# A change to a kernel

A Trainium2 kernel in raw Bass. Each change is traced through the code before it is run; then its result is given, and at the end why.

## The inputs

From the reference program:

~~~python
kernel_name = 'mk_flamingo_gated_d1_seqx_r4_7e499d'
~~~

The reference program's inputs, by name, type and shape:

~~~text
x: float32 [16, 128, 512]
ctx_2048: float32 [16, 128, 512]
g_xattn: float32 [1]
g_ffn: float32 [1]
L0_xattn_gamma: float32 []
L0_ffn_down_w: float32 [512, 256]
L0_ffn_down_b: float32 [256]
L0_ffn_up_w: float32 [256, 512]
L0_ffn_up_b: float32 [512]
L0_ffn_router_w: float32 [512, 8]
L0_ffn_router_b: float32 [8]
L0_ffn_shared_w1: float32 [256, 256]
L0_ffn_shared_b1: float32 [256]
L0_ffn_shared_w2: float32 [256, 256]
L0_ffn_shared_b2: float32 [256]
L0_ffn_core_w: float32 [512, 512]
L0_ffn_core_b: float32 [512]
L0_ffn_e0_w1: float32 [256, 256]
L0_ffn_e0_b1: float32 [256]
L0_ffn_e0_w2: float32 [256, 256]
L0_ffn_e0_b2: float32 [256]
L0_ffn_e1_w1: float32 [256, 512]
L0_ffn_e1_b1: float32 [512]
L0_ffn_e1_w2: float32 [512, 256]
L0_ffn_e1_b2: float32 [256]
L0_ffn_e2_w1: float32 [256, 768]
L0_ffn_e2_b1: float32 [768]
L0_ffn_e2_w2: float32 [768, 256]
L0_ffn_e2_b2: float32 [256]
L0_ffn_e3_w1: float32 [256, 1024]
L0_ffn_e3_b1: float32 [1024]
L0_ffn_e3_w2: float32 [1024, 256]
L0_ffn_e3_b2: float32 [256]
L0_ffn_e4_w1: float32 [256, 256]
L0_ffn_e4_b1: float32 [256]
L0_ffn_e4_w2: float32 [256, 256]
L0_ffn_e4_b2: float32 [256]
L0_ffn_e5_w1: float32 [256, 512]
L0_ffn_e5_b1: float32 [512]
L0_ffn_e5_w2: float32 [512, 256]
L0_ffn_e5_b2: float32 [256]
L0_ffn_e6_w1: float32 [256, 768]
L0_ffn_e6_b1: float32 [768]
L0_ffn_e6_w2: float32 [768, 256]
L0_ffn_e6_b2: float32 [256]
L0_ffn_e7_w1: float32 [256, 1024]
L0_ffn_e7_b1: float32 [1024]
L0_ffn_e7_w2: float32 [1024, 256]
L0_ffn_e7_b2: float32 [256]
~~~

## The kernel

This version passes the check below. Parts that the changes do not touch are left out, as marked.

~~~python
from contextlib import ExitStack
import numpy as np
import concourse.bass as bass
from concourse import mybir
F32 = mybir.dt.float32
F16 = mybir.dt.float16
U32 = mybir.dt.uint32
I32 = mybir.dt.int32
ALU = mybir.AluOpType
ACT = mybir.ActivationFunctionType
AX = mybir.AxisListType
P = 128
B, D, L = 16, 128, 512
NH, DH = 8, 16
QUADS = NH // 2
LB = L // P
SCALE = DH ** -0.5
EPS = 1e-5
HID = [256, 512, 768, 1024, 256, 512, 768, 1024]
E = len(HID)
LAT = 256
NT = sum(HID) // P
COST_LAMBDA = 1e-7
TILES = [h // P for h in HID] + [LAT // P]
FIRST = [sum(TILES[:e]) for e in range(E + 1)]
NTS = sum(TILES)
C_W1 = 0
C_W2 = C_W1 + NTS * LAT
C_DOWN = C_W2 + NTS * LAT
C_CORE = C_DOWN + LB * LAT
C_UP = C_CORE + LB * L
NCOL = C_UP + 2 * L
WCH = NCOL // B
R_ZERO = 127
R_MAX = 127
K_ID, K_M1, K_M2, K_ME, K_MO, K_PH, K_IOTA, K_COST, K_E = 0, 128, 256, 384, 385, 386, 388, 396, 428
NCONST = 460
G4 = 4
NG = B // G4
BLK = 256
ROWS = B * D
REGION = ROWS + BLK
DUMP = E * REGION
HALVES = [1 if t <= 4 else 2 for t in TILES[:E]]
HBASE = [sum(HALVES[:e]) for e in range(E)]
NJ = (2 * ROWS // BLK + E - 1) * 2 - HALVES.count(1)
# ... lines 47 to 49 left out
    def __init__(self, sem, step=1):
        self.sem, self.step, self.value, self.at = sem, step, 0, {}
    def plan(self, *key, n=1):
        self.value += self.step * n
        self.at[key] = self.value
class Clock:
    def __init__(self, eng, period, setup, apart=False):
        self.eng, self.turn, self.period, self.setup = eng, None, period, setup
        self.apart = apart
    def wait(self, tally, *key, apart=False):
        if key not in tally.at:
            assert self.turn is None and key[0] < 0
            return
        v = tally.at[key]
        if self.turn is not None:
            later = (key[0] + self.period,) + key[1:]
            v = v + self.turn * (tally.at[later] - v)
            if apart or self.apart:
                v = self.eng.to_reg(v)
                self.eng.wait_ge(self.setup.sem, self.setup.value)
        self.eng.wait_ge(tally.sem, v)
    def index(self, n):
        return n if self.turn is None else n + self.turn * self.period
def pack(inputs):
# ... lines 74 to 79 left out
    rest = [kt(g(n)).reshape(P, -1) for n in ("down_w", "core_w", "up_w")]
# ... lines 81 to 87 left out
    b2[E] = f(g("shared_b2"))
    rw = np.zeros((P, LB, 32), np.float32)
    rw[:, :, :E] = kt(g("router_w"))
    return wall, bcol, b2, rw
def half_columns(b1):
    cols = []
    for e in range(E):
        for s in range(HALVES[e]):
            both = np.zeros((P, 8), np.float32)
            n = min(4, TILES[e] - 4 * s)
            both[:, :n] = b1[e][:, 4 * s:4 * s + n]
            both[:, 4:4 + n] = 1
            cols.append(both)
    return cols
def constants():
# ... lines 103 to 107 left out
    c[E, K_M2 + E] = 0.1
    even = (np.arange(P) % 32) < DH
    c[:, K_ME], c[:, K_MO] = even, ~even
    c[:, K_PH] = -0.5
    c[:, K_IOTA:K_IOTA + E] = np.arange(E)
    c[:, K_COST:K_COST + 4 * E] = np.tile(np.float32(COST_LAMBDA) * np.array([2 * LAT * h for h in HID], np.float32), 4)
# ... lines 114 to 120 left out
    packed = [e + 8 * (HALVES[e] - 1) + 16 * HBASE[e] + 256 * FIRST[e] for e in range(E)]
    d[:, K2_PACK:K2_PACK + E] = np.diff([0] + packed)
    return c
def program(nc, x, ctx_kv, gx, gf, gamma, wall, bcol, b2, rw, rb, upb, coreb, const, ones, out):
    x1s = nc.dram_tensor("x1_rows", [B, P, L], F32, kind="Internal").ap()
    us = nc.dram_tensor("u_rows", [B, P, L], F32, kind="Internal").ap()
    sq = nc.dram_tensor("q_scratch", [B, 2, P, L], F16, kind="Internal").ap()
    sk = nc.dram_tensor("k_scratch", [B, 2, P, L], F16, kind="Internal").ap()
    sd = nc.dram_tensor("den_scratch", [B, 2, NH, L], F32, kind="Internal").ap()
    with ExitStack() as whole:
        ps = lambda n, s, c: c.enter_context(nc.psum_tensor(n, s, F32))
        sb = lambda n, s, d=F32, c=whole: c.enter_context(nc.sbuf_tensor(n, s, d))
        sem = lambda n: whole.enter_context(nc.semaphore(n))
        keep = {
            "cst": sb("cst", [P, NCONST]), "whi": sb("whi", [P, NCOL], F16), "wlo": sb("wlo", [P, NCOL], F16),
            "gate": sb("gate", [P, 6]),
            "X": sb("X", [P, G4, L]), "XA": sb("XA", [P, G4, L]), "u": sb("u", [P, G4, L]),
        }
        with ExitStack() as c:
            parts_a, ends = attention(nc, c, keep, sb, ps, sem, x, ctx_kv, gx, gf, gamma, wall, const, ones, x1s, us, sq, sk, sd)
        with ExitStack() as c:
            parts_b = ffn(nc, c, keep, sb, ps, sem, ends, x1s, us, bcol, b2, rw, rb, upb, coreb, const, out)
            block = c.enter_context(nc.Block())
            def both(name):
                def run(eng):
                    tail, rest = parts_b[name](eng)
                    parts_a[name](eng, tail)
                    rest()
                return run
            block.sync(both("sync"))
            block.tensor(both("tensor"))
            block.scalar(both("scalar"))
            block.vector(both("vector"))
            block.gpsimd(both("gpsimd"))
def attention(nc, c, keep, sb, ps, sem, x, ctx_kv, gx, gf, gamma, wall, const, ones, x1s, us, sq, sk, sd):
    cst, whi, wlo, gate = keep["cst"], keep["whi"], keep["wlo"], keep["gate"]
    ident = cst[:, K_ID:K_ID + P]
    A = lambda n, s, d=F32: sb(n, s, d, c)
    X, XA, u = keep["X"], keep["XA"], keep["u"]
    xt = [X[:, i, :] for i in range(2)]
    ct = [X[:, 2 + i, :] for i in range(2)]
    wst = [v[:, :, :].rearrange("p t q -> p (t q)")[:, 0:WCH] for v in (XA, u)]
    stacks = lambda i: [A(f"{n}{i}", [P, 2, QUADS, L], F16) for n in ("QS", "KS")] + [A(f"VT{i}", [P, LB, 2, QUADS, 32])]
    pair = [stacks(0)]
    qhl = [A(f"qhl{i}", [P, 2, L], F16) for i in range(2)]
    khl = [A(f"khl{i}", [P, 2, L], F16) for i in range(2)]
    qf, stats = A("qf", [P, L]), A("stats", [P, 6])
    pair.append(stacks(1))
    QS, KS, VT = zip(*pair)
    mx = A("mx", [P, 32])
    mrow = A("mrow", [16, P], F16)
    Pb = [A(f"P{i}", [P, L]) for i in range(8)]
    mv = [A(f"mv{i}", [P, 2]) for i in range(2)]
    ln = [A(f"ln{i}", [P, 4]) for i in range(2)]
    U = [A(f"U{g}", [P, L]) for g in range(2)]
    tn = A("tn", [P, L])
    cme = A("cme", [P, 2])
    dc, rc = A("dc", [P, NH * L // P]), A("rc", [P, NH * L // P])
    rd = A("rd", [P, L])
    ao = [A(f"ao{i}", [P, L]) for i in range(2)]
    xr, statx, mvx, lnx = A("xr", [P, L]), A("statx", [P, 6]), A("mvx", [P, 2]), A("lnx", [P, 4])
    nat = [ps(f"nat{i}", [P, 2, L], c) for i in range(2)]
    ring = [ps(f"ring{i}", [P, L], c) for i in range(3)]
    pv = ps("pv", [P, L], c)
    T = lambda n, step=1: Tally(sem(n), step)
    t_cst, t_gates, t_one, t_vt, t_gate = T("a_cst", 16), T("a_gates", 16), T("a_ones", 16), T("a_vt"), T("a_gate")
    t_set = [T(f"a_set{i}") for i in range(2)]
    t_x, t_c, t_wl = ([T(f"{n}_in{i}", 16) for i in range(2)] for n in ("x", "ctx", "w"))
    t_sq, t_sk = T("q_out", 16), T("k_out", 16)
    t_stk = [T(f"stack_in{g}", 16) for g in range(2)]
    t_m = [T(f"max_row_in{g}", 16) for g in range(2)]
    t_ds, t_dc, t_rs, t_rb = T("den_out", 16), T("den_in", 16), T("recip_out", 16), T("recip_in", 16)
    t_st, t_xr, t_us = T("x1_out", 16), T("x_again", 16), T("u_out", 16)
    t_nat, t_ring, t_pv = T("pe_nat"), T("pe_ring"), T("pe_pv")
    t_use, t_ev = T("act_ring"), T("act_evac")
    t_max, t_dve, t_pool = T("dve_max"), T("dve_small"), T("pool")
    t_cst.plan("all")
    STEPS, BEHIND = 8, 7
    def pe_jobs(w):
        jobs = []
        for s in range(STEPS):
            t, n = divmod(STEPS * w + s - BEHIND, STEPS)
            for half in range(2):
                if 0 <= t < B:
                    jobs.append(("st", t, n, half))
                if w < B:
                    jobs.append(("nat", w, 2 * s + half))
            if 0 <= t < B:
                jobs.append(("st", t, n, 2))
            before, m = divmod(STEPS * w + s - BEHIND - 1, STEPS)
            if 0 <= before < B:
                jobs.append(("pv", before, m))
            if 0 <= t < B:
                jobs.append(("st", t, n, 3))
            if s == 0 and 1 <= w <= B:
                jobs.append(("m", w - 1, 1))
            if s == 1 and w < B:
                jobs += [("vt", w, 0), ("vt", w, 1)]
            if s == 4 and w < B:
                jobs.append(("m", w, 0))
        return jobs
    WINDOWS = range(B + 2)
    ring_keys = []
    for w in WINDOWS:
        for kind, *key in pe_jobs(w):
            if kind == "nat":
                t_nat.plan(*key); t_max.plan(*key)
            elif kind == "pv":
                t_pv.plan(*key)
                if key[1] % 4 == 3:
                    t_ev.plan(key[0], key[1] // 4)
            else:
                k = (key[0], kind, *key[1:])
                ring_keys.append(k)
                t_ring.plan(*k); t_use.plan(*k)
    place = {k: n for n, k in enumerate(ring_keys)}
    def dve_small(w):
        return ([(w + 1, "stats"), (w + 1, "aggr")] if w + 1 < B else []) + \
               ([(w - 3, "xstats"), (w - 3, "xaggr")] if w >= 3 else []) + \
               ([(w - 2, "recip")] if 2 <= w < B + 2 else [])
    def pool_jobs(w):
        jobs = []
        if 2 <= w < B + 2:
            jobs += [(w - 2, n) for n in ("na", "nb", "num")]
        if w + 1 < B:
            keys, queries = ("kh", "kl"), ("negm", "veps", "rstd", "rs", "qf", "qh", "ql")
            jobs += [(w + 1, n) for n in (queries + keys if w < 0 else keys + queries)]
        if w >= 3:
            jobs += [(w - 3, n) for n in ("xnegm", "xveps", "xrstd", "u")]
        if 0 <= w < B:
            jobs += [(w, "whi"), (w, "wlo")]
        if 2 <= w < B + 2:
            jobs += [(w - 2, "att"), (w - 2, "x1")]
        return jobs
    for w in range(-1, B + 3):
        for k in dve_small(w):
            t_dve.plan(*k)
        for k in pool_jobs(w):
            t_pool.plan(*k)
        if w + 1 < B:
            for t_ in (t_x[(w + 1) % 2], t_c[(w + 1) % 2], t_sq, t_sk):
                t_.plan(w + 1)
            for g in range(2):
                t_stk[g].plan(w + 1, n=6)
        if 0 <= w < B:
            t_wl[w % 2].plan(w)
            for g in range(2):
                t_m[g].plan(w)
        if 2 <= w < B + 2:
            t_ds.plan(w - 2, n=2)
            t_rb.plan(w - 2)
            for t_ in (t_dc, t_rs, t_xr):
                t_.plan(w - 2)
        if w >= 3:
            t_us.plan(w - 3)
            t_st.plan(w - 3)
    assert (B - 1,) in t_st.at and (B - 1,) in t_us.at
    def over_windows(eng, body, tail, apart=False):
        ck = Clock(eng, 2, t_cst, apart)
        for w in range(-1, 4):
            body(ck, w)
        with eng.Fori(0, (B - 6) // 2) as turn:
            ck.turn = turn
            body(ck, 4)
            body(ck, 5)
        ck.turn = None
        for w in range(B - 2, B + 2):
            tail.get(w, lambda: None)()
            body(ck, w)
    late = {}
    def sync(sp, tail):
        def stack(ck, b, g, side):
            scr, dst, parts, stored = ((sq, QS[b % 2], (0, 1, 0), t_sq), (sk, KS[b % 2], (0, 0, 1), t_sk))[side]
            ck.wait(stored, b)
            ck.wait(t_ring, b - 2, "st", 4 * g + 3, 3)
            if b < 2:
                sp.wait_ge(t_set[b].sem, 2)
            for n, part in enumerate(parts):
                src = scr[ck.index(b), part].rearrange("(j g d) q -> g d j q", g=2, d=DH)[g]
                sp.dma_start(dst[DH * n:DH * n + DH, g, :, :], src).then_inc(t_stk[g].sem, 16)
        def row_of_ones(i):
            sp.wait_ge(t_set[i].sem, 2)
            sp.dma_start(KS[i][R_MAX:R_MAX + 1, :, :, :].rearrange("o g j q -> o (g j q)"), ones).then_inc(t_one.sem, 16)
        def load_x(ck, b):
            ck.wait(t_pool, b - 2, "qf")
            sp.dma_start(xt[b % 2], x[ck.index(b)]).then_inc(t_x[b % 2].sem, 16)
        def load_ctx(ck, b):
            ck.wait(t_pool, b - 2, "kl")
            ck.wait(t_ring, b - 2, "vt", 1)
            sp.dma_start(ct[b % 2], ctx_kv[ck.index(b)]).then_inc(t_c[b % 2].sem, 16)
        def load_weights(ck, n):
            ck.wait(t_pool, n - 2, "wlo")
            sp.dma_start(wst[n % 2], wall[:, bass.ds(ck.index(n) * WCH, WCH)]).then_inc(t_wl[n % 2].sem, 16)
        def body(ck, w):
            b, t, s = w + 1, w - 2, w - 3
            if w < 0:
                load_x(ck, 0)
                sp.dma_start(cst[:, :], const[:, 0:NCONST]).then_inc(t_cst.sem, 16)
                load_ctx(ck, 0)
                for dst, src in ((gate[:, 0:1], gx.partition_broadcast(P)),
                                 (gate[:, 1:2], gf.partition_broadcast(P)), (gate[:, 2:3], gamma.partition_broadcast(P))):
                    sp.dma_start(dst, src).then_inc(t_gates.sem, 16)
                load_x(ck, 1)
                load_ctx(ck, 1)
# ... lines 325 to 327 left out
            if t >= 0:
                ck.wait(t_ev, t, 1)
                for g in range(2):
                    r = DH * (1 - g)
                    sp.dma_start(sd[ck.index(t), 0].rearrange("(j g) q -> g j q", g=2)[g], U[g][r:P:32, :]).then_inc(t_ds.sem, 16)
            if 0 <= w < B - 1:
                load_weights(ck, w + 1)
            if t >= 0:
                ck.wait(t_ds, t)
                ck.wait(t_dve, t - 1, "recip")
                sp.dma_start(dc[:, :], sd[ck.index(t), 0].rearrange("h (s q) -> (h s) q", s=P // NH)).then_inc(t_dc.sem, 16)
            if 0 <= w < B - 2:
                load_ctx(ck, w + 2)
            if b < B:
                for side in ((0, 1) if w < 0 else (1, 0)):
                    scr, parts, t_, last = ((sq, qhl, t_sq, "ql"), (sk, khl, t_sk, "kl"))[side]
                    ck.wait(t_pool, b, last)
                    if side == 0 and t >= 0:
                        ck.wait(t_dve, t, "recip")
                        sp.dma_start(sd[ck.index(t), 1].rearrange("h (s q) -> (h s) q", s=P // NH), rc[:, :]).then_inc(t_rs.sem, 16)
                    sp.dma_start(scr[ck.index(b)].rearrange("t p q -> p t q"), parts[b % 2][:, :, :]).then_inc(t_.sem, 16)
                if w < 0:
                    stack(ck, b, 0, 0)
                    stack(ck, b, 0, 1)
            if b >= B and t >= 0:
                ck.wait(t_dve, t, "recip")
                sp.dma_start(sd[ck.index(t), 1].rearrange("h (s q) -> (h s) q", s=P // NH), rc[:, :]).then_inc(t_rs.sem, 16)
            if t >= 0:
                ck.wait(t_rs, t)
                ck.wait(t_pool, t - 1, "att")
                sp.dma_start(rd[:, :], sd[ck.index(t), 1].unsqueeze(1).broadcast_to([NH, DH, L])).then_inc(t_rb.sem, 16)
            if s >= 0:
                ck.wait(t_pool, s, "x1")
                sp.dma_start(x1s[ck.index(s)], ao[s % 2][:, :]).then_inc(t_st.sem, 16)
                ck.wait(t_pool, s, "u")
                sp.dma_start(us[ck.index(s)], xr[:, :]).then_inc(t_us.sem, 16)
                tail.get((w, "loads"), lambda: None)()
            if 0 <= w and b < B:
                stack(ck, b, 0, 1)
                stack(ck, b, 0, 0)
            if t >= 0:
                ck.wait(t_us, t - 1)
                sp.dma_start(xr[:, :], x[ck.index(t)]).then_inc(t_xr.sem, 16)
            if b < B:
                stack(ck, b, 1, 1)
# ... lines 373 to 376 left out
        def last_x1():
            sp.wait_ge(t_pool.sem, t_pool.at[B - 1, "x1"])
            sp.dma_start(x1s[B - 1], ao[(B - 1) % 2][:, :]).then_inc(t_st.sem, 16)
        def last_u():
            sp.wait_ge(t_pool.sem, t_pool.at[B - 1, "u"])
            sp.dma_start(us[B - 1], xr[:, :]).then_inc(t_us.sem, 16)
        late["sync"] = last_x1, last_u
        over_windows(sp, body, tail, apart=True)
    def tensor(pe, tail):
        pe.wait_ge(t_cst.sem, 16)
        def ring_free(ck, key):
            n = place[key] - 3
            if n >= 0:
                ck.wait(t_use, *ring_keys[n])
        def body(ck, w):
            if w < 0:
                return
            for kind, b, *rest in pe_jobs(w):
                i = b % 2
                if kind == "nat":
                    k, = rest
                    g, j = k // 8, k % 8 // 2
                    if k % 8 == 0:
                        ck.wait(t_stk[g], b)
                    ck.wait(t_max, *((b, k - 2) if k >= 2 else (b - 1, k + 14)))
                    for h in range(2):
                        q0 = (2 * (k % 2) + h) * P
                        m = pe.matmul(nat[k % 2][:, h, :], QS[i][0:R_ZERO, g, j, q0:q0 + P], KS[i][0:R_ZERO, g, j, :],
                                      start=True, stop=True)
                    m.then_inc(t_nat.sem, 1)
                elif kind == "st":
                    s, j = rest
                    g, lb = s // 4, s % 4
                    if lb == 0 and j == 0:
                        ck.wait(t_m[g], b)
                        if b == 0 and g == 0:
                            pe.wait_ge(t_one.sem, 16 * 2)
                    key = (b, "st", s, j)
                    ring_free(ck, key)
                    pe.matmul(ring[place[key] % 3][:, :], KS[i][0:R_MAX + 1, g, j, lb * P:lb * P + P],
                              QS[i][0:R_MAX + 1, g, j, :], start=True, stop=True).then_inc(t_ring.sem, 1)
                elif kind == "pv":
                    s, = rest
                    g, lb = s // 4, s % 4
                    if s == 0:
                        ck.wait(t_use, b, "vt", 1)
                    if lb == 0:
                        ck.wait(t_ev, *((b, 0) if g else (b - 1, 1)))
                    ck.wait(t_use, b, "st", s, 3)
                    for j in range(QUADS):
                        m = pe.matmul(pv[32 * j:32 * j + 32, :], VT[i][:, lb, g, j, :], Pb[4 * (s % 2) + j][:, :],
                                      start=(lb == 0), stop=(lb == 3))
                    m.then_inc(t_pv.sem, 1)
                elif kind == "m":
                    g, = rest
                    key = (b, "m", g)
                    ck.wait(t_max, b, 8 * g + 7)
                    ring_free(ck, key)
                    pe.transpose(ring[place[key] % 3][0:16, 0:P], mx[:, 16 * g:16 * g + 16], ident).then_inc(t_ring.sem, 1)
                else:
                    a, = rest
                    key = (b, "vt", a)
                    if a == 0:
                        ck.wait(t_c[b % 2], b)
                    ring_free(ck, key)
                    for n in range(2):
                        lb = 2 * a + n
                        m = pe.transpose(ring[place[key] % 3][:, n * P:n * P + P], ct[i][:, lb * P:lb * P + P], ident)
                    m.then_inc(t_ring.sem, 1)
        over_windows(pe, body, tail)
    def scalar(act, tail):
        act.wait_ge(t_gates.sem, 16 * 3)
        act.activation(gate[:, 3:5], gate[:, 0:2], ACT.Tanh).then_inc(t_gate.sem, 1)
        act.wait_ge(t_vt.sem, 2)
        def max_row(ck, b, g):
            ck.wait(t_use, b, "m", g)
            act.dma_start(QS[b % 2][R_MAX:R_MAX + 1, g, :, :].rearrange("o j q -> o (j q)").rearrange("o (r p) -> o r p", p=P),
                          mrow[:, :]).then_inc(t_m[g].sem, 16)
        def value_sums(ck, b, s):
            ck.wait(t_pv, b, s)
            ck.wait(t_pool, b - 1, "nb")
            ck.wait(t_ds, b - 1)
            act.copy(U[s // 4][:, :], pv[:, :]).then_inc(t_ev.sem, 1)
        def body(ck, w):
            if w < 0:
                return
            row = sums = None
            for kind, b, *rest in pe_jobs(w):
                i = b % 2
                if kind == "nat":
                    continue
                if kind == "pv":
                    s, = rest
                    if s % 4 == 3:
                        sums = b, s
                    continue
                key = (b, kind, *rest)
                bank = ring[place[key] % 3]
                ck.wait(t_ring, *key)
                if kind == "st":
                    s, j = rest
                    if j == 0:
                        ck.wait(t_pv, *((b, s - 2) if s >= 2 else (b - 1, s + 6)))
                    act.activation(Pb[4 * (s % 2) + j][:, :], bank[:, :], ACT.Exp).then_inc(t_use.sem, 1)
                    if row:
                        max_row(ck, *row)
                        row = None
                    if sums:
                        value_sums(ck, *sums)
                        sums = None
                elif kind == "m":
                    g, = rest
                    if g == 1:
                        ck.wait(t_m[0], b)
                    else:
                        ck.wait(t_m[1], b - 1)
                    act.mul(mrow[:, :], bank[0:16, 0:P], -1.0).then_inc(t_use.sem, 1)
                    row = b, g
                    if w == 0:
                        max_row(ck, *row)
                        row = None
                else:
                    a, = rest
                    src = bank[:, 0:2 * P].rearrange("p (l j g d) -> p l g j d", l=2, g=2, d=DH)
                    for g in range(2):
                        m = act.copy(VT[i][:, 2 * a:2 * a + 2, g, :, DH * g:DH * g + DH], src[:, :, g, :, :])
                    m.then_inc(t_use.sem, 1)
            if row:
                max_row(ck, *row)
            if sums:
                value_sums(ck, *sums)
        over_windows(act, body, tail)
    def vector(dve, tail):
        dve.memset(KS[0][:, :, :, :], 0.0).then_inc(t_set[0].sem, 1)
        PLACED = {1: ("stats",), 2: ("aggr",), 4: ("xstats",), 5: ("xaggr",), 7: ("recip",)}
        def small(ck, b, what):
            i = b % 2
            if what == "stats":
                ck.wait(t_x[b % 2], b)
                dve.bn_stats(stats[:, :], xt[i]).then_inc(t_dve.sem, 1)
            elif what == "aggr":
                ck.wait(t_dve, b, "stats", apart=True)
                dve.bn_aggr(mv[i][:, :], stats[:, :]).then_inc(t_dve.sem, 1)
            elif what == "xstats":
                ck.wait(t_pool, b, "x1")
                dve.bn_stats(statx[:, :], ao[i][:, :]).then_inc(t_dve.sem, 1)
            elif what == "xaggr":
                ck.wait(t_dve, b, "xstats", apart=True)
                ck.wait(t_pool, b - 1, "xveps", apart=True)
                dve.bn_aggr(mvx[:, :], statx[:, :]).then_inc(t_dve.sem, 1)
            else:
                ck.wait(t_dc, b)
                ck.wait(t_rs, b - 1)
                dve.reciprocal(rc[:, :], dc[:, :]).then_inc(t_dve.sem, 1)
        def body(ck, w):
            todo = dve_small(w)
            if w < 0:
                small(ck, *todo.pop(0))
                small(ck, *todo.pop(0))
                dve.memset(QS[0][:, :, :, :], 0.0).then_inc(t_set[0].sem, 1)
            if 0 <= w < B:
                for k in range(16):
                    ck.wait(t_nat, w, k)
                    dve.tensor_reduce(mx[:, 2 * k:2 * k + 2], nat[k % 2][:, :, :], AX.X, ALU.max).then_inc(t_max.sem, 1)
                    if todo and (todo[0][1] in PLACED.get(k, ())):
                        small(ck, *todo.pop(0))
            for job in todo:
                small(ck, *job)
            if w < 0:
                dve.memset(KS[1][:, :, :, :], 0.0).then_inc(t_set[1].sem, 1)
                dve.memset(QS[1][:, :, :, :], 0.0).then_inc(t_set[1].sem, 1)
        def last_stats():
            for what in ("xstats", "xaggr"):
                small(Clock(dve, 2, t_cst), B - 1, what)
        late["vector"] = last_stats
        over_windows(dve, body, tail)
    def gpsimd(pool, tail):
        for i in range(2):
            pool.memset(VT[i][:, :, :, :, :], 1.0).then_inc(t_vt.sem, 1)
        pool.wait_ge(t_cst.sem, 16)
        def job(ck, b, what):
# ... lines 558 to 560 left out
            if what == "na":
                ck.wait(t_ev, b, 1)
                ck.wait(t_pool, b - 1, "att")
                done(pool.tensor_scalar(tn[:, :], U[0][:, :], cme[:, 0:1], 1.0, ALU.mult, ALU.mult))
# ... lines 565 to 603 left out
            elif what == "qh":
                ck.wait(t_pool, b, "qf")
                ck.wait(t_sq, b - 2)
                done(pool.tensor_scalar(qhl[i][:, 0, :], qf[:, :], 1.0, 1.0, ALU.mult, ALU.mult))
            elif what == "ql":
                ck.wait(t_pool, b, "qh")
                done(pool.tensor_tensor(qhl[i][:, 1, :], qf[:, :], qhl[i][:, 0, :], ALU.subtract))
            elif what == "kh":
                ck.wait(t_c[b % 2], b)
                ck.wait(t_sk, b - 2)
                done(pool.tensor_scalar(khl[i][:, 0, :], ct[i], 1.0, 1.0, ALU.mult, ALU.mult))
            elif what == "kl":
# ... lines 616 to 624 left out
        def body(ck, w):
            for k in pool_jobs(w):
                tail.get(k, lambda: None)()
                job(ck, *k)
            if w < 0:
                pool.wait_ge(t_gate.sem, 1)
                pool.tensor_tensor(gate[:, 5:6], gate[:, 3:4], gate[:, 2:3], ALU.mult).then_inc(t_gate.sem, 1)
                pool.wait_ge(t_gate.sem, 2)
                pool.tensor_scalar(cme[:, 0:2], cst[:, K_ME:K_ME + 2], gate[:, 5:6], None, ALU.mult).then_inc(t_gate.sem, 1)
                pool.wait_ge(t_gate.sem, 3)
        def last_norm():
            for what in ("xnegm", "xveps", "xrstd", "u"):
                job(Clock(pool, 2, t_cst), B - 1, what)
        late["gpsimd"] = last_norm
        over_windows(pool, body, tail, apart=True)
    def free_stacks(eng):
        eng.wait_ge(t_ring.sem, t_ring.at[B - 2, "st", 7, 3])
    def free_scores(eng):
        eng.wait_ge(t_ring.sem, t_ring.at[B - 1, "st", 7, 3])
    def free_early(eng):
        eng.wait_ge(t_ring.sem, t_ring.at[B - 2, "st", 7, 3])
        eng.wait_ge(t_pv.sem, t_pv.at[B - 2, 7])
        eng.wait_ge(t_sq.sem, t_sq.value)
        eng.wait_ge(t_sk.sem, t_sk.value)
    def free_products(eng):
        eng.wait_ge(t_pv.sem, t_pv.value)
        eng.wait_ge(t_use.sem, t_use.value)
        eng.wait_ge(t_ev.sem, t_ev.value)
    def free_hosts(eng):
        eng.wait_ge(t_pool.sem, t_pool.at[B - 2, "wlo"])
        eng.wait_ge(t_ring.sem, t_ring.at[B - 1, "vt", 1])
    def free_weights(eng):
        eng.wait_ge(t_pool.sem, t_pool.at[B - 1, "wlo"])
    def free_last(eng):
        eng.wait_ge(t_st.sem, t_st.value)
        eng.wait_ge(t_us.sem, t_us.value)
    def free_all(eng):
        eng.wait_ge(t_st.sem, t_st.value)
    def stored(eng, b):
        eng.wait_ge(t_st.sem, t_st.at[b,])
        eng.wait_ge(t_us.sem, t_us.at[b,])
    def scores_read(eng):
        eng.wait_ge(t_max.sem, t_max.value)
    return ({"sync": sync, "tensor": tensor, "scalar": scalar, "vector": vector, "gpsimd": gpsimd},
            {"stacks": free_stacks, "early": free_early, "products": free_products, "hosts": free_hosts, "weights": free_weights, "all": free_all, "last": free_last,
             "stored": stored, "scores": scores_read, "scores_done": free_scores, "late": late})
def ffn(nc, c, keep, sb, ps, sem, ends, x1s, us, bcol, b2, rw, rb, upb, coreb, const, out):
    cst, whi, wlo, gate = keep["cst"], keep["whi"], keep["wlo"], keep["gate"]
    ident = cst[:, K_ID:K_ID + P]
    A = lambda n, s, d=F32: sb(n, s, d, c)
    X, XA, u = keep["X"], keep["XA"], keep["u"]
    gsc = nc.dram_tensor("g_rows", [DUMP + BLK, 2 * LAT], F16, kind="Internal").ap()
    ysc = nc.dram_tensor("y_rows", [NJ * BLK, LAT], F32, kind="Internal").ap()
    xbs = nc.dram_tensor("xb_rows", [B, P, L], F32, kind="Internal").ap()
# ... lines 679 to 709 left out
    XB = A("XB", [P, G4, L])
# ... lines 711 to 723 left out
    Y = [ps(f"Y{i}", [P, G4, LAT], c) for i in range(2)]
    EH = [ps(f"EH{i}", [P, 2, L], c) for i in range(2)]
    H = [EH[i // 2][:, i % 2, :] for i in range(4)]
    RT = [Y[1][:, 2 * i:2 * i + 2, :].rearrange("p t q -> p (t q)").bitcast(F16) for i in range(2)]
    EY = [Y[1][:, 2 * i:2 * i + 2, :] for i in range(2)]
    T = lambda n, step=1: Tally(sem(n), step)
# ... lines 730 to 742 left out
    R_ = lambda names: [("r", n) for n in names]
# ... lines 744 to 766 left out
    ENGINES = (("pe", t_pe), ("act", t_act), ("dve", t_dve), ("pool", t_pool))
    BODIES = range(NG + 1)
# ... lines 769 to 779 left out
    ring = []
# ... lines 781 to 783 left out
    place = {o: n for n, o in enumerate(ring)}
    bank = lambda *o: H[place[o] % 4]
# ... lines 786 to 801 left out
    PLACES = ["last", "base", "is", "wb", "cb", "wh", "hh", "rank", "int", "low", "high", "far", "sum", "place"]
# ... lines 803 to 808 left out
    C_ORDER = list(range(12, 16)) + list(range(12))
    C_GROUPS = [C_ORDER[4 * g:4 * g + 4] for g in range(NG)]
# ... lines 811 to 835 left out
    def wait(eng, tally, *key):
        if key in tally.at:
            eng.wait_ge(tally.sem, tally.at[key])
        else:
            assert key[0] in (-1, NG) or key[0] == "C" and key[1] < 0, key
    def sync(sp):
        def load_u(r):
            ends["stored"](sp, (r + 1) * G4 - 1)
            if r >= 2:
                wait(sp, t_pe, r - 2, "uT", LB - 1)
            sp.dma_start(ub[r % 2][:, :, :], us[r * G4:(r + 1) * G4].rearrange("t p q -> p t q")).then_inc(t_uu[r % 2].sem, 16)
        def load_x(r):
            ends["stored"](sp, (r + 1) * G4 - 1)
            if r >= 2:
                wait(sp, t_xs, r - 2)
            sp.dma_start(xb[r % 2][:, :, :], x1s[r * G4:(r + 1) * G4].rearrange("t p q -> p t q")).then_inc(t_xx[r % 2].sem, 16)
        def in_15():
            ends["hosts"](sp)
            load_u(0)
            load_x(0)
        def before_17():
            ends["scores_done"](sp)
            sp.dma_start(cs2[:, :], const[:, NCONST:NCONST + NCONST2]).then_inc(t_in2.sem, 16)
            sp.dma_start(tabs[:, :], bcol[:, NTS + 2:NTS + 2 + 8 * sum(HALVES)]).then_inc(t_in2.sem, 16)
        def before_16():
            ends["stacks"](sp)
            for dst, src in ((bc[:, :], bcol[:, 0:NTS + 2]), (b2s[:, :], b2), (rws[:, :, :], rw), (tb[:, :], upb.partition_broadcast(P)),
                             (lp[:, :], coreb.partition_broadcast(P)),
                             (rbb[:, :, :], rb.unsqueeze(0).broadcast_to([G4, E]).partition_broadcast(P))):
                sp.dma_start(dst, src).then_inc(t_in.sem, 16)
        def rest():
            last_x1, last_u = ends["late"]["sync"]
            last_x1()
# ... lines 869 to 892 left out
            sp.wait_ge(t_zr.sem, 16 * (E + 1))
            wait(sp, t_pe, NG - 1, "uT", LB - 1)
            def load(j):
                at = sp.value_load(ro[0:1, j:j + 1], min_val=0, max_val=DUMP)
                if j >= 4:
                    wait(sp, t_pe, "E", j - 4, "h", 1)
                sp.dma_start_transpose(gT[j % 4], gsc[bass.ds(at, BLK), :]).then_inc(t_gt[j % 4].sem, 16)
# ... lines 900 to 922 left out
    def tensor(pe):
        def three(dst, wc, mh, ml, first, last, swap=False, skip=False):
            for n, (a, b) in enumerate(((whi, mh), (wlo, mh), (whi, ml))):
                l, r = (b, a[:, wc]) if swap else (a[:, wc], b)
                m = pe.matmul(dst, l, r, start=first and n == 0, stop=last and n == 2, skip_group_check=skip)
            return m
        def bias_products(lo, hi):
            for n in range(lo, hi, 4):
                for k, (g_, w_, q) in enumerate((g_, w_, q) for g_, w_ in ((gbh, whi), (gbl, whi), (gbh, wlo)) for q in range(4)):
                    wc = slice(C_W2 + (n + q) * LAT, C_W2 + (n + q + 1) * LAT)
                    m = pe.matmul(Y[0][32 * q:32 * q + 32, 0, :], g_[:, n + q, :], w_[:, wc],
                                  start=(n == 0 and k < 4), stop=(n == NT - 4 and k >= 8))
            return m
# ... lines 936 to 1048 left out
        def output(j, v):
# ... lines 1050 to 1064 left out
            m.then_inc(t_pe.sem, 1)
        def rest():
            ends["scores"](pe)
            ends["products"](pe)
            for o in seq("pe", 0):
                if o[1] == "rk":
                    pe.wait_ge(t_z.sem, 5)
                    pe.matmul(Y[1][:, 0, :], cst[:, K_M1:K_M1 + P], zs[:, :], start=True, stop=False)
                    pe.matmul(Y[1][:, 0, :], cst[:, K_M2:K_M2 + P], b2s[:, :], start=False, stop=True).then_inc(t_z.sem, 1)
                    pe.wait_ge(t_in2.sem, t_in2.value)
                    pe.wait_ge(t_zd.sem, 6)
# ... lines 1076 to 1111 left out
        def ring_c(o):
            n = cplace[o] - 4
            if n >= 0:
                g, name, i = cring[n]
                wait(pe, t_dve, "C", g, "ol" if name == "ot" else "fin", i)
            else:
                for n in range(2):
                    wait(pe, t_act, "E", NJ - 1, n)
                    wait(pe, t_act, "E", NJ - 2, n)
        return {}, rest
    def scalar(act):
# ... lines 1123 to 1170 left out
        def columns(j):
            v = act.value_load(bo[0:1, j:j + 1], min_val=0, max_val=8 * (sum(HALVES) - 1))
            if j >= 2:
                wait(act, t_act, "E", j - 2, 1)
            act.copy(bcur[:, j % 2, :], tabs[:, bass.ds(v, 8)]).then_inc(t_bc.sem, 1)
        def rest():
            ends["early"](act)
            act.wait_ge(t_in.sem, t_in.value)
# ... lines 1179 to 1218 left out
    def vector(dve):
        wide = lambda v: v.unsqueeze(2).broadcast_to([P, G4, E])
        R = lambda n: red[:, n, :]
# ... lines 1222 to 1439 left out
        def constant_terms():
            dve.wait_ge(t_z.sem, 1)
            for e in range(E):
                n = slice(FIRST[e], FIRST[e] + TILES[e])
                m = dve.tensor_copy(gbh[:, n, e], gb[:, n])
            m.then_inc(t_z.sem, 1)
            dve.wait_ge(t_z.sem, 2)
            for e in range(E):
                n = slice(FIRST[e], FIRST[e] + TILES[e])
                m = dve.tensor_tensor(gbl[:, n, e], gb[:, n], gbh[:, n, e], ALU.subtract)
            m.then_inc(t_z.sem, 1)
        def rest():
            for k in range(LB):
                do(0, "ul", k)
# ... lines 1454 to 1462 left out
            dve.memset(Gp[:, :, E:E + 1], 1.0).then_inc(t_zd.sem, 1)
            dve.tensor_copy(ident16, ident).then_inc(t_zd.sem, 1)
            dve.memset(carry[:, 0, :], 0.0).then_inc(t_zd.sem, 1)
            dve.memset(hc[:, :, :], 0.0).then_inc(t_zd.sem, 1)
# ... lines 1467 to 1512 left out
        def combine(g):
            for i, t in enumerate(C_GROUPS[g]):
                wait(dve, t_yg[i], "C", g)
                for k in range(2):
                    if k == 1:
                        wait(dve, t_dve, "C", g, "y1", i)
                    dve.scalar_tensor_tensor(out=acc[:, t, :], in0=yg[i][:, k * LAT:(k + 1) * LAT],
                                             scalar=gat[:, t // G4, k, t % G4:t % G4 + 1], in1=acc[:, t, :],
                                             op0=ALU.mult, op1=ALU.add).then_inc(t_dve.sem, 1)
        NQ = NG * 2 * G4
        line = lambda v: v[:, :, :, :].rearrange("p r n t -> p (r n t)")
        one_hot, part = (v.bitcast(F32)[:, 0:NQ * E].rearrange("p (q e) -> p q e", e=E) for v in tmp)
# ... lines 1525 to 1567 left out
        def collect(j):
            wait(dve, t_pe, "E", j, "y")
            if j >= 2:
                wait(dve, t_ys[j % 2], j - 2)
            if j >= 1:
                wait(dve, t_dve, "E", j - 1, "y")
            dve.scalar_tensor_tensor(out=ysb[j % 2][:, :, :], in0=ysb[1 - j % 2][:, :, :], scalar=flag[:, j:j + 1],
                                     in1=EY[j % 2], op0=ALU.mult, op1=ALU.add).then_inc(t_dve.sem, 1)
        return {}, rest
    def gpsimd(pool):
# ... lines 1578 to 1608 left out
        def before_att_14():
            pool.wait_ge(t_in.sem, t_in.value)
            pool.tensor_tensor(tb[:, :], tb[:, :], lp[:, :], ALU.add).then_inc(t_zp.sem, 1)
            pool.wait_ge(t_zp.sem, 1)
            pool.tensor_scalar(tb[:, :], tb[:, :], gate[:, 4:5], 1.0, ALU.mult, ALU.mult).then_inc(t_zp.sem, 1)
        def rest():
            ends["products"](pool)
            for r in BODIES:
# ... lines 1617 to 1641 left out
def kernel(**inputs):
# ... lines 1643 to 1653 left out
    args = {n: nc.dram_tensor(f"in_{n}", a.shape, mybir.dt.from_np(a.dtype), kind="ExternalInput").ap()
            for n, a in data.items()}
    out = nc.dram_tensor("out_0", (B, D, L), F32, kind="ExternalOutput").ap()
# ... lines 1657 to 1660 left out
~~~

## The check

Each version is built for the chip and then run in the instruction-level simulator with its race detector on. The run must end, and the outputs must be finite and agree with the reference within bounds. A version can fail by a data race, a semaphore race, a deadlock, NaN or inf, wrong values, a read of memory that it has not written, or a refusal by the build. The simulator fills memory that was never written with NaN and refuses most reads of bytes that still belong to an earlier tile.

## Change 1, to the kernel above

~~~diff
--- before.py
+++ after.py
@@ -31,8 +31,10 @@
 C_UP = C_CORE + LB * L
 NCOL = C_UP + 2 * L
 WCH = NCOL // B
-R_ZERO = 127
-R_MAX = 127
+PARTS = 3
+K_QK = PARTS * DH
+R_MAX = K_QK
+HALF = 64
 K_ID, K_M1, K_M2, K_ME, K_MO, K_PH, K_IOTA, K_COST, K_E = 0, 128, 256, 384, 385, 386, 388, 396, 428
 NCONST = 460
 G4 = 4
@@ -124,8 +126,8 @@
 def program(nc, x, ctx_kv, gx, gf, gamma, wall, bcol, b2, rw, rb, upb, coreb, const, ones, out):
     x1s = nc.dram_tensor("x1_rows", [B, P, L], F32, kind="Internal").ap()
     us = nc.dram_tensor("u_rows", [B, P, L], F32, kind="Internal").ap()
-    sq = nc.dram_tensor("q_scratch", [B, 2, P, L], F16, kind="Internal").ap()
-    sk = nc.dram_tensor("k_scratch", [B, 2, P, L], F16, kind="Internal").ap()
+    sq = nc.dram_tensor("q_scratch", [B, NH, PARTS, DH, L], F16, kind="Internal").ap()
+    sk = nc.dram_tensor("k_scratch", [B, NH, PARTS, DH, L], F16, kind="Internal").ap()
     sd = nc.dram_tensor("den_scratch", [B, 2, NH, L], F32, kind="Internal").ap()
     with ExitStack() as whole:
         ps = lambda n, s, c: c.enter_context(nc.psum_tensor(n, s, F32))
@@ -160,15 +162,18 @@
     xt = [X[:, i, :] for i in range(2)]
     ct = [X[:, 2 + i, :] for i in range(2)]
     wst = [v[:, :, :].rearrange("p t q -> p (t q)")[:, 0:WCH] for v in (XA, u)]
-    stacks = lambda i: [A(f"{n}{i}", [P, 2, QUADS, L], F16) for n in ("QS", "KS")] + [A(f"VT{i}", [P, LB, 2, QUADS, 32])]
+    def stacks(i):
+        own = [A(f"{n}{i}", [P, 2, QUADS // 2, L], F16) for n in ("QS", "KS")]
+        A(f"gap{i}", [P, 2, QUADS, L], F16)
+        return own + [A(f"VT{i}", [P, LB, 2, QUADS, 32])]
     pair = [stacks(0)]
     qhl = [A(f"qhl{i}", [P, 2, L], F16) for i in range(2)]
     khl = [A(f"khl{i}", [P, 2, L], F16) for i in range(2)]
     qf, stats = A("qf", [P, L]), A("stats", [P, 6])
     pair.append(stacks(1))
     QS, KS, VT = zip(*pair)
-    mx = A("mx", [P, 32])
-    mrow = A("mrow", [16, P], F16)
+    mx = A("mx", [P, 2, 2, 8])
+    mrow = [A(f"mrow{g}", [16, P], F16) for g in range(2)]
     Pb = [A(f"P{i}", [P, L]) for i in range(8)]
     mv = [A(f"mv{i}", [P, 2]) for i in range(2)]
     ln = [A(f"ln{i}", [P, 4]) for i in range(2)]
@@ -184,7 +189,6 @@
     pv = ps("pv", [P, L], c)
     T = lambda n, step=1: Tally(sem(n), step)
     t_cst, t_gates, t_one, t_vt, t_gate = T("a_cst", 16), T("a_gates", 16), T("a_ones", 16), T("a_vt"), T("a_gate")
-    t_set = [T(f"a_set{i}") for i in range(2)]
     t_x, t_c, t_wl = ([T(f"{n}_in{i}", 16) for i in range(2)] for n in ("x", "ctx", "w"))
     t_sq, t_sk = T("q_out", 16), T("k_out", 16)
     t_stk = [T(f"stack_in{g}", 16) for g in range(2)]
@@ -200,18 +204,14 @@
         jobs = []
         for s in range(STEPS):
             t, n = divmod(STEPS * w + s - BEHIND, STEPS)
+            before, m = divmod(STEPS * w + s - BEHIND - 1, STEPS)
             for half in range(2):
                 if 0 <= t < B:
-                    jobs.append(("st", t, n, half))
+                    jobs += [("st", t, n, 2 * half), ("st", t, n, 2 * half + 1)]
                 if w < B:
                     jobs.append(("nat", w, 2 * s + half))
-            if 0 <= t < B:
-                jobs.append(("st", t, n, 2))
-            before, m = divmod(STEPS * w + s - BEHIND - 1, STEPS)
-            if 0 <= before < B:
-                jobs.append(("pv", before, m))
-            if 0 <= t < B:
-                jobs.append(("st", t, n, 3))
+                if 0 <= before < B:
+                    jobs.append(("pv", before, m, half))
             if s == 0 and 1 <= w <= B:
                 jobs.append(("m", w - 1, 1))
             if s == 1 and w < B:
@@ -226,8 +226,9 @@
             if kind == "nat":
                 t_nat.plan(*key); t_max.plan(*key)
             elif kind == "pv":
-                t_pv.plan(*key)
-                if key[1] % 4 == 3:
+                if key[2] == 1:
+                    t_pv.plan(*key[:2])
+                if key[1:] in ([3, 1], [7, 1]):
                     t_ev.plan(key[0], key[1] // 4)
             else:
                 k = (key[0], kind, *key[1:])
@@ -258,10 +259,12 @@
         for k in pool_jobs(w):
             t_pool.plan(*k)
         if w + 1 < B:
-            for t_ in (t_x[(w + 1) % 2], t_c[(w + 1) % 2], t_sq, t_sk):
+            for t_ in (t_x[(w + 1) % 2], t_c[(w + 1) % 2]):
                 t_.plan(w + 1)
+            for t_ in (t_sq, t_sk):
+                t_.plan(w + 1, n=PARTS)
             for g in range(2):
-                t_stk[g].plan(w + 1, n=6)
+                t_stk[g].plan(w + 1, n=4)
         if 0 <= w < B:
             t_wl[w % 2].plan(w)
             for g in range(2):
@@ -290,17 +293,16 @@
     late = {}
     def sync(sp, tail):
         def stack(ck, b, g, side):
-            scr, dst, parts, stored = ((sq, QS[b % 2], (0, 1, 0), t_sq), (sk, KS[b % 2], (0, 0, 1), t_sk))[side]
+            scr, dst, stored = ((sq, QS[b % 2], t_sq), (sk, KS[b % 2], t_sk))[side]
             ck.wait(stored, b)
             ck.wait(t_ring, b - 2, "st", 4 * g + 3, 3)
-            if b < 2:
-                sp.wait_ge(t_set[b].sem, 2)
-            for n, part in enumerate(parts):
-                src = scr[ck.index(b), part].rearrange("(j g d) q -> g d j q", g=2, d=DH)[g]
-                sp.dma_start(dst[DH * n:DH * n + DH, g, :, :], src).then_inc(t_stk[g].sem, 16)
+            for a in range(2):
+                src = scr[ck.index(b)].rearrange("(n a g) r d q -> g a (r d) n q", a=2, g=2)[g, a]
+                sp.dma_start(dst[HALF * a:HALF * a + K_QK, g, :, :], src).then_inc(t_stk[g].sem, 16)
         def row_of_ones(i):
-            sp.wait_ge(t_set[i].sem, 2)
-            sp.dma_start(KS[i][R_MAX:R_MAX + 1, :, :, :].rearrange("o g j q -> o (g j q)"), ones).then_inc(t_one.sem, 16)
+            for a in range(2):
+                r = HALF * a + R_MAX
+                sp.dma_start(KS[i][r:r + 1, :, :, :].rearrange("o g n q -> o (g n q)"), ones[:, 0:QUADS * L]).then_inc(t_one.sem, 16)
         def load_x(ck, b):
             ck.wait(t_pool, b - 2, "qf")
             sp.dma_start(xt[b % 2], x[ck.index(b)]).then_inc(t_x[b % 2].sem, 16)
@@ -340,12 +342,13 @@
                 load_ctx(ck, w + 2)
             if b < B:
                 for side in ((0, 1) if w < 0 else (1, 0)):
-                    scr, parts, t_, last = ((sq, qhl, t_sq, "ql"), (sk, khl, t_sk, "kl"))[side]
+                    scr, hl, order, t_, last = ((sq, qhl, (0, 1, 0), t_sq, "ql"), (sk, khl, (0, 0, 1), t_sk, "kl"))[side]
                     ck.wait(t_pool, b, last)
                     if side == 0 and t >= 0:
                         ck.wait(t_dve, t, "recip")
                         sp.dma_start(sd[ck.index(t), 1].rearrange("h (s q) -> (h s) q", s=P // NH), rc[:, :]).then_inc(t_rs.sem, 16)
-                    sp.dma_start(scr[ck.index(b)].rearrange("t p q -> p t q"), parts[b % 2][:, :, :]).then_inc(t_.sem, 16)
+                    for r, part in enumerate(order):
+                        sp.dma_start(scr[ck.index(b), :, r], hl[b % 2][:, part, :]).then_inc(t_.sem, 16)
                 if w < 0:
                     stack(ck, b, 0, 0)
                     stack(ck, b, 0, 1)
@@ -395,14 +398,13 @@
                 i = b % 2
                 if kind == "nat":
                     k, = rest
-                    g, j = k // 8, k % 8 // 2
+                    g, n, q0 = k // 8, k % 8 // 4, k % 4 * P
                     if k % 8 == 0:
                         ck.wait(t_stk[g], b)
                     ck.wait(t_max, *((b, k - 2) if k >= 2 else (b - 1, k + 14)))
-                    for h in range(2):
-                        q0 = (2 * (k % 2) + h) * P
-                        m = pe.matmul(nat[k % 2][:, h, :], QS[i][0:R_ZERO, g, j, q0:q0 + P], KS[i][0:R_ZERO, g, j, :],
-                                      start=True, stop=True)
+                    for a in range(2):
+                        r = slice(HALF * a, HALF * a + K_QK)
+                        m = pe.matmul(nat[k % 2][:, a, :], QS[i][r, g, n, q0:q0 + P], KS[i][r, g, n, :], start=True, stop=True)
                     m.then_inc(t_nat.sem, 1)
                 elif kind == "st":
                     s, j = rest
@@ -410,29 +412,33 @@
                     if lb == 0 and j == 0:
                         ck.wait(t_m[g], b)
                         if b == 0 and g == 0:
-                            pe.wait_ge(t_one.sem, 16 * 2)
+                            pe.wait_ge(t_one.sem, 16 * 4)
                     key = (b, "st", s, j)
                     ring_free(ck, key)
-                    pe.matmul(ring[place[key] % 3][:, :], KS[i][0:R_MAX + 1, g, j, lb * P:lb * P + P],
-                              QS[i][0:R_MAX + 1, g, j, :], start=True, stop=True).then_inc(t_ring.sem, 1)
+                    r, n = slice(HALF * (j % 2), HALF * (j % 2) + R_MAX + 1), j // 2
+                    pe.matmul(ring[place[key] % 3][:, :], KS[i][r, g, n, lb * P:lb * P + P],
+                              QS[i][r, g, n, :], start=True, stop=True).then_inc(t_ring.sem, 1)
                 elif kind == "pv":
-                    s, = rest
+                    s, half = rest
                     g, lb = s // 4, s % 4
-                    if s == 0:
-                        ck.wait(t_use, b, "vt", 1)
-                    if lb == 0:
-                        ck.wait(t_ev, *((b, 0) if g else (b - 1, 1)))
-                    ck.wait(t_use, b, "st", s, 3)
+                    if half == 0:
+                        if s == 0:
+                            ck.wait(t_use, b, "vt", 1)
+                        if lb == 0:
+                            ck.wait(t_ev, *((b, 0) if g else (b - 1, 1)))
+                        ck.wait(t_use, b, "st", s, 3)
+                    q = slice(half * L // 2, (half + 1) * L // 2)
                     for j in range(QUADS):
-                        m = pe.matmul(pv[32 * j:32 * j + 32, :], VT[i][:, lb, g, j, :], Pb[4 * (s % 2) + j][:, :],
-                                      start=(lb == 0), stop=(lb == 3))
-                    m.then_inc(t_pv.sem, 1)
+                        m = pe.matmul(pv[32 * j:32 * j + 32, q], VT[i][:, lb, g, j, :], Pb[4 * (s % 2) + j][:, q],
+                                      start=(lb == 0 and half == 0), stop=(lb == 3), skip_group_check=True)
+                    if half == 1:
+                        m.then_inc(t_pv.sem, 1)
                 elif kind == "m":
                     g, = rest
                     key = (b, "m", g)
                     ck.wait(t_max, b, 8 * g + 7)
                     ring_free(ck, key)
-                    pe.transpose(ring[place[key] % 3][0:16, 0:P], mx[:, 16 * g:16 * g + 16], ident).then_inc(t_ring.sem, 1)
+                    pe.transpose(ring[place[key] % 3][0:16, 0:P], mx[:, g, :, :].rearrange("p a k -> p (a k)"), ident).then_inc(t_ring.sem, 1)
                 else:
                     a, = rest
                     key = (b, "vt", a)
@@ -450,8 +456,7 @@
         act.wait_ge(t_vt.sem, 2)
         def max_row(ck, b, g):
             ck.wait(t_use, b, "m", g)
-            act.dma_start(QS[b % 2][R_MAX:R_MAX + 1, g, :, :].rearrange("o j q -> o (j q)").rearrange("o (r p) -> o r p", p=P),
-                          mrow[:, :]).then_inc(t_m[g].sem, 16)
+            act.dma_start(QS[b % 2][R_MAX:P:HALF, g, :, :].rearrange("a n q -> a (n q)"), mrow[g][:, :]).then_inc(t_m[g].sem, 16)
         def value_sums(ck, b, s):
             ck.wait(t_pv, b, s)
             ck.wait(t_pool, b - 1, "nb")
@@ -466,8 +471,8 @@
                 if kind == "nat":
                     continue
                 if kind == "pv":
-                    s, = rest
-                    if s % 4 == 3:
+                    s, half = rest
+                    if s % 4 == 3 and half == 1:
                         sums = b, s
                     continue
                 key = (b, kind, *rest)
@@ -486,11 +491,8 @@
                         sums = None
                 elif kind == "m":
                     g, = rest
-                    if g == 1:
-                        ck.wait(t_m[0], b)
-                    else:
-                        ck.wait(t_m[1], b - 1)
-                    act.mul(mrow[:, :], bank[0:16, 0:P], -1.0).then_inc(t_use.sem, 1)
+                    ck.wait(t_m[g], b - 1)
+                    act.mul(mrow[g][:, :], bank[0:16, 0:P], -1.0).then_inc(t_use.sem, 1)
                     row = b, g
                     if w == 0:
                         max_row(ck, *row)
@@ -507,7 +509,6 @@
                 value_sums(ck, *sums)
         over_windows(act, body, tail)
     def vector(dve, tail):
-        dve.memset(KS[0][:, :, :, :], 0.0).then_inc(t_set[0].sem, 1)
         PLACED = {1: ("stats",), 2: ("aggr",), 4: ("xstats",), 5: ("xaggr",), 7: ("recip",)}
         def small(ck, b, what):
             i = b % 2
@@ -533,18 +534,14 @@
             if w < 0:
                 small(ck, *todo.pop(0))
                 small(ck, *todo.pop(0))
-                dve.memset(QS[0][:, :, :, :], 0.0).then_inc(t_set[0].sem, 1)
             if 0 <= w < B:
                 for k in range(16):
                     ck.wait(t_nat, w, k)
-                    dve.tensor_reduce(mx[:, 2 * k:2 * k + 2], nat[k % 2][:, :, :], AX.X, ALU.max).then_inc(t_max.sem, 1)
+                    dve.tensor_reduce(mx[:, k // 8, :, k % 8], nat[k % 2][:, :, :], AX.X, ALU.max).then_inc(t_max.sem, 1)
                     if todo and (todo[0][1] in PLACED.get(k, ())):
                         small(ck, *todo.pop(0))
             for job in todo:
                 small(ck, *job)
-            if w < 0:
-                dve.memset(KS[1][:, :, :, :], 0.0).then_inc(t_set[1].sem, 1)
-                dve.memset(QS[1][:, :, :, :], 0.0).then_inc(t_set[1].sem, 1)
         def last_stats():
             for what in ("xstats", "xaggr"):
                 small(Clock(dve, 2, t_cst), B - 1, what)
~~~

### Trace

1. The diff in order.
 - Constants: `R_ZERO` goes; `PARTS = 3`, `K_QK = 48`, `R_MAX = 48`, `HALF = 64`.
 - `sq`, `sk` become `[B, NH, 3, DH, L]` in DRAM.
 - `QS`, `KS` shrink to `[P, 2, 2, L]`, with an unused `gap`. `mx` becomes `[P, 2, 2, 8]`; `mrow` becomes two tiles.
 - `t_set` and the four memsets go.
 - `pe_jobs`: st in pairs, pv in two halves. `t_pv`, `t_ev` planned on half 1.
 - `t_sq`, `t_sk` planned with n=3, `t_stk` with n=4.
 - `stack`, `row_of_ones` and the scratch stores are rewritten.
 - PE operands of nat, st, pv and m change; `t_one` threshold 64.
 - ScalarE: `max_row`, the mrow wait and the sums condition. VectorE: the output slice of `mx`.

2. Space. Old QS+KS are 2 × 8192 = 16384 B. New: 2 × 4096 + gap 8192 = 16384 B, so VT keeps its address. `mx` stays 128 B. `mrow` grows 256 → 512 B. Sum: cst 1840, whi/wlo 102400, gate 32, X/XA/u 24576 = 128848. Attention: stacks and VT 40960, qhl/khl 8192, qf 2048, stats 32, mx 128, mrow 512, Pb 16384, mv/ln 128, U 4096, tn 2048, cme 32, dc/rc 256, rd 2048, ao 4096, xr 2048, small 96 = 83104. Total 211952 B, against about 208 KiB usable by the Trainium skill's SBUF page. It fits by about 900 B.

3. Everything from `Pb` upward moves by 256 B, and the FFN tensors reuse these addresses. Can an FFN tensor with a weak wait now lie on a later-living attention tensor? The attention tensors move up, and the ones above (Pb, then U, tn, rd, ao, xr) are in general released later than those below. An FFN address near a boundary therefore in general meets an earlier-released neighbour; on the first 256 B of old Pb0 it meets mrow1, and mrow1's last use precedes Pb's. The FFN allocation lines are left out, so this stays a small risk.

4. Head mapping. Source `"(n a g) r d q -> g a (r d) n q"[g, a]` gives head 4n+2a+g; the old one was 2j+g, so j = 2n+a. In st, a = `j % 2`, n = `j // 2`: j=3 gives a=1, n=1, head 6+g. VT stays indexed `g, j`. Consistent.

5. Scratch stores. `scr[ck.index(b), :, r]` is [8,16,512] against [128,512]; flat order is h·16+d, the partition order of `hl`. The retained `rd` load pairs the same two shapes. Orders (0,1,0) and (0,0,1) give hi·hi + lo·hi + hi·lo. Each of b adds 3 × 16 and `plan(n=PARTS)` agrees. `stack` waits for the full count of b before the next b's stores are issued, so the three DMAs on one semaphore are not confused with the next ones.

6. Stack counts. Per g: two sides × two a = 4 DMAs = 64, planned n=4. Can b+1's DMAs satisfy b's wait? For b ≥ 2 the `t_ring` (b-2, st, 4g+3, 3) wait follows PE's wait for b-1 in queue order. For b=1, g=0, `load_ctx(2)` before it waits for `vt` (0,1), after nat(0,0). For b=1, g=1, the removed `t_set` wait was met by memsets that never depended on `t_stk`, so no such order was lost; part of the surrounding sync body is left out.

7. Who writes each row that is read? nat reads rows 0..47 and 64..111, all from `stack`. st reads 0..48 and 64..112. KS rows 48 and 112 come from `row_of_ones`: 2 × 2 × 512 = 2048 elements = `QUADS * L`. Two calls, each two DMAs, give 64, which is `16 * 4`. The calls are in left-out lines, but the old threshold 32 implies two. QS rows 48 and 112 come from `max_row`, waited by `t_m[g]`. Rows 49..63 and 113..127 stay NaN and no operand names them. The memsets are not needed, and no printed line still names `t_set`.

8. `max_row` destination `R_MAX:P:HALF` = rows 48, 112, shape [2,1024]; source [16,128]. Source row is a·8 + (4n+qb), from `mx[:, g, a, k % 8]`, so flat element a·1024 + n·512 + qb·128 + p. It matches `(n q)`. Will differing factorings be accepted? The rd load already differs in dims, though its last dim matches; this is the least precedented operand. Neither side steps partitions in a later dim, and the Trainium skill describes read and write descriptors with different counts in one DMA.

9. `mrow[g]` reuse waits `t_m[g]` for b-1, the DMA that read it. At b=0 the key is absent and skipped. QS rows 48/112 of b-2 were last read by st(b-2), whose ring results ScalarE consumed before m(b,g), so the WAR is closed.

10. `mx`: g=0 columns are rewritten for b+1 at k=0, after PE has passed m(b,0). m(b,1) in window b+1 runs after nat 0,1, while g=1 columns are rewritten only from k=8, whose nat follows m(b,1) on PE. Matmuls complete in order. Disjoint halves; closed.

11. Row tiles. nat a=0 starts at row 0 and a=1 at row 64, both legal starts. The Trainium skill's PSUM page says different row tiles of one tiling mode in one bank × quadrant collide. `nat[k % 2][:, a, :]` is 2 KiB per a, so each a has its own bank. Consecutive ring jobs use different ring banks, and a bank is reused only after `ring_free` sees ScalarE's read. No collision.

12. pv halves. lb 0, half 0 has start for each quadrant: bits of the full 2 KiB bank clear, columns 0..255 set. Half 1 has start False on clear bits, so columns 256..511 are overwritten. Nothing restarts the bank between them, since the next start is the next lb 0. Lb 1..3 add in both halves. The t_ev wait stands before half 0 and covers half 1. `skip_group_check` is already used in `three`. Values are right.

13. Counts: key is a list, so `key[1:] in ([3, 1], [7, 1])` matches; eight t_pv and two t_ev per b, as incremented.

14. Deadlock. Step s of window w runs pv m=s of w-1 and st n=s+1 (at s=7, st n=0 of the next batch). Exp of st n, j=0 waits pv n-2, finished one step earlier. pv(4, half 0) waits t_ev(b,0); `value_sums` for 3 runs after exp st(5,0), issued earlier. For m=7, `sums` is set by the last job and flushed after the loop; pv(0) of the next b then waits for it after st 1,0 and 1,1, with no later PE work needed by that flush. Pb slots: exp st(s+2) waits `t_pv` at half 1 of s. The last window B handles pv 0..7 of B-1. No cycle.

15. Weighing. No certain fault. The riskiest new access is the `max_row` DMA with unequal factorings, closed on order by step 8; then come the 256 B shift and the halved pv group, closed by `start=(lb == 0 and half == 0)`. A pass is forecast.

Verdict before the run: it passes the check (chance of passing: 78 in 100).

### Result

The version failed with a semaphore race.

~~~text
SemaphoreRace: SP (I-106) increments semaphore 114:stack_in1 from 64 to 80 and is not ordered after PE (I-1649)'s wait for it >= 64, which can be met by SP (I-76) (incremented it to 16), SP (I-77) (incremented it to 32), SP (I-79) (incremented it to 48), SP (I-80) (incremented it to 64) and also by SP (I-77) (incremented it to 32), SP (I-79) (incremented it to 48), SP (I-80) (incremented it to 64) and this update: on hardware the wait may pass after either.
~~~

## Trying a fix

PE (I-1649) is the nat wait on `t_stk[1]` for b=0: four DMAs, 64. SP (I-76, I-77, I-79, I-80) are those DMAs; I-106, 64 to 80, is the first DMA of `stack(ck, 1, 1, 1)`. The `t_ring` key for b-2 is absent there, and the only PE work that `load_ctx(2)` waits for is `vt` (0, 1), which PE issues before nat k=8. Step 6 missed this pair. The new scratch store has outer sizes 8 and 128, so it likely runs on eight DMA engines where the old store ran on sixteen; its completion then vouches for fewer earlier increments. That store line likely set the race off. A repair can order I-106 after the wait or after the four counted increments. The latter needs one SP wait and no PE progress. From b=2 `t_ring` gives the order.

~~~diff
--- before.py
+++ after.py
@@ -297,4 +297,6 @@
             ck.wait(stored, b)
             ck.wait(t_ring, b - 2, "st", 4 * g + 3, 3)
+            if b == 1 and side == 1:
+                ck.wait(t_stk[g], 0)
             for a in range(2):
                 src = scr[ck.index(b)].rearrange("(n a g) r d q -> g a (r d) n q", a=2, g=2)[g, a]
~~~

Before either group's first stack DMA of b=1, SP now waits until all four increments of b=0 have landed, so PE's wait for 64 cannot be met by a later one. SP waits only for DMAs it issued in the window before, so no cycle arises, and no count or space changes. The remaining risk is a second fault behind this one: the `max_row` DMA with unequal factorings, the halved pv group, or the addresses shifted by 256 B. Chance of passing: 77 in 100.

The patched version passed the check.

The run confirms that ordering b = 1's increments after b = 0's four landed ones ends the race; the patched version was not run on a chip. The patch cures the fault and gives up, for g = 1, the freedom of b = 1's stack loads to overlap those of b = 0. It stands at `side == 1` alone, so it also rests on the g = 1, side 0 call coming after the printed `stack(ck, b, 1, 1)`; that call is in left-out lines. For g = 0 the wait is spare, since `vt` (0, 1) already follows nat 0. The eight-engine account of what set the race off remains untested.

## Why change 1 failed

For a wait for at least a count, an uncounted increment is safe if ordered after the wait or after the increments counted. The message decides the case. The earlier kernel's `t_set` wait followed memsets independent of PE. The Trainium skill's DMA page asks for one semaphore per in-flight slot and reports stale reads on trn2; a chip could read unfinished rows.

The trace in hindsight. Step 6 went wrong. It asked the right question, and its answers for b ≥ 2 and for b = 1, g = 0 hold. For b = 1, g = 1 it wrote "so no such order was lost". That compares the change with its predecessor and names no line that orders SP after PE's wait at k = 8, nor one that orders it after the four counted increments. The assumption was that an order not lost must exist.

Step 15's "No certain fault" inherited this.

The earlier passing kernel has the same shared tally, with 96 for 64. Its removed `sp.wait_ge(t_set[b].sem, 2)` delayed SP without supplying either order. The rewritten scratch stores were a possible source of a lost order that step 5 did not weigh: it checked their counts and shapes, but not how many DMA engines they use. The patched version supplies the order directly and so leaves that question open.

To carry over. When a change alters the DMA counts, DMA shapes or start-up waits around a semaphore shared by successive batches, find for each early batch, where the period-2 reuse wait is skipped, the line that orders its first increment after the consumer's previous wait or after the increments which that wait counts. That the removed wait did not supply an order does not show that one exists.
